# A change to a kernel

A Trainium2 kernel in raw Bass. Each change is traced through the code before it is run; then its result is given, and at the end why.

## The inputs

From the reference program:

~~~python
kernel_name = 'mk_audio_tower_d1_tok_audfeat512_r4_9bf9b0'
~~~

The reference program's inputs, by name, type and shape:

~~~text
x: float32 [32, 256, 64]
L0_tok_kernel: float32 [9, 64, 128]
L0_tok_bias: float32 [128]
L0_attn_in_proj_w: float32 [128, 644]
L0_attn_conv_w: float32 [384, 1, 4]
L0_attn_conv_b: float32 [384]
L0_attn_dt_bias: float32 [4]
L0_attn_A_log: float32 [4]
L0_attn_D_skip: float32 [4]
L0_attn_norm_w: float32 [256]
L0_attn_out_proj_w: float32 [256, 128]
L0_ffn_ln_in_g: float32 [128]
L0_ffn_ln_in_b: float32 [128]
L0_ffn_router_w: float32 [128, 16]
L0_ffn_router_b: float32 [16]
L0_ffn_ew1: float32 [16, 128, 512]
L0_ffn_eb1: float32 [16, 512]
L0_ffn_ew2: float32 [16, 512, 128]
L0_ffn_eb2: float32 [16, 128]
L0_ffn_sw1: float32 [128, 256]
L0_ffn_sb1: float32 [256]
L0_ffn_sw2: float32 [256, 128]
L0_ffn_sb2: float32 [128]
L0_ffn_ff_ln_g: float32 [128]
L0_ffn_ff_ln_b: float32 [128]
L0_ffn_ff_w1: float32 [128, 512]
L0_ffn_ff_b1: float32 [512]
L0_ffn_ff_w2: float32 [512, 128]
L0_ffn_ff_b2: float32 [128]
~~~

## The kernel

This version passes the check below. Parts that the changes do not touch are left out, as marked.

~~~python
import concourse.bass as bass
from concourse import mybir
from collections import namedtuple
from contextlib import ExitStack
Unit = namedtuple("Unit", "u n q")
def skewed(eng, body, units, turns=2):
    def unit(i, c):
        return Unit(turns * i + c, i + c // turns, c % turns)
    body(unit(0, 0), None, None)
    body(unit(0, 1), unit(0, 0), None)
    for c in range(turns):
        body(unit(0, c + 2), unit(0, c + 1), unit(0, c))
# ... lines 13 to 30 left out
def ahead(eng, front, back, units, lead, turns=2):
    def unit(i, c):
        return Unit(turns * i + c, i + c // turns, c % turns)
    def both(i, c):
        back(unit(i, c))
# ... lines 36 to 46 left out
    for c in range(steps, units):
        back(unit(0, c))
def later(eng, counter, value):
    if not isinstance(value, int) or value > 0:
        eng.wait_ge(counter, value)
def audio_tower(nc, x2, tok_kernel, tok_bias, in_proj, conv_w, conv_b, dt_bias, A_log, D_skip, norm_w,
# ... lines 53 to 61 left out
    SEQS, LIN, CIN, TAPS = 32, 256, 64, 9
    L = LIN - TAPS + 1
    F = 128
    CH = L // 2
    UNITS = SEQS // 2
    NCH = 2 * SEQS
    UT = 2 * L
    NH, HD, NS = 4, 64, 64
    DI = NH * HD
    KC = 4
    PADL = KC - 1
# ... lines 73 to 78 left out
    T = SEQS * L
# ... lines 80 to 87 left out
    GROUPS = [range(u, u + 2) for u in range(0, UNITS - 2, 2)] + [range(u, u + 1) for u in (UNITS - 2, UNITS - 1)]
# ... lines 89 to 93 left out
    with ctx:
        def sb(name, shape, dt=fp32):
            return ctx.enter_context(nc.sbuf_tensor(name, shape, dt))
        def sem(name):
            return ctx.enter_context(nc.semaphore(name))
        ident = sb("ident", [128, 128])
        ones_col = sb("ones_col", [128, 1])
        minus_half = sb("minus_half", [128, 8])
        euler = sb("euler", [128, 16])
        eps_row = sb("eps_row", [128, 4])
        keep = sb("keep", [CH, 4 * NH])
        wait_carrier = sb("wait_carrier", [1, 1])
# ... lines 106 to 111 stand in the diff
        d_col = sb("d_col", [128, 2])
        nw = sb("nw", [128, 2])
        scale = sb("scale", [CH, NCH])
        lng = sb("lng", [128, 1])
        lnb = sb("lnb", [128, 1])
        rw = sb("rw", [128, E])
        rb = sb("rb", [CH, E])
        w_s1 = sb("w_s1", [128, DSH])
# ... lines 120 to 144 left out
        ve3 = sb("ve3", [CH, 4])
        rs3 = sb("rs3", [CH, 4])
        ve8 = sb("ve8", [CH, 8])
        rs8 = sb("rs8", [CH, 8])
        zero_src = sb("zero_src", [128, F + 1])
        idx = [sb(f"idx{q}", [128, 16], i32) for q in range(2)]
        seen = sb("seen", [CH, E])
        seen16 = sb("seen16", [CH, E], bf16)
# ... lines 153 to 159 stand in the diff
        def take(parts, *shape):
            n = 1
            for k in shape:
                n *= k
            v = arena[0:parts, pos[0]:pos[0] + n]
            pos[0] += n
            assert pos[0] <= ARENA, pos[0]
            if len(shape) == 2:
                v = v.rearrange("p (a b) -> p a b", b=shape[1])
            if len(shape) == 3:
                v = v.rearrange("p (a b c) -> p a b c", b=shape[1], c=shape[2])
            return v
        def take_pair(name, shape):
            n = 1
            for k in shape[1:]:
                n *= k
            pair = []
            for part in ("hi", "lo"):
                pos[0] += pos[0] % 8 and 8 - pos[0] % 8
                pair.append(nc.alloc_sbuf_tensor_at(f"{name}_{part}", shape, mybir.dt.float32r,
                                                    offset=arena_at + 4 * pos[0]))
                pos[0] += n
                assert pos[0] <= ARENA, pos[0]
            return pair
        pos[0] = 0
        diag2 = take(CH, 2, L)
        w_out = take(128, 2, F)
        persist_end = pos[0]
        x_all = take(128, 2 * SEQS, CIN)
        x_sq = take(128, 2 * SEQS, CIN)
        sq = take(128, 2 * SEQS)
        wsq = take(CH, NCH)
        wnorm = take(CH, NCH)
        small = take(CH, NCH)
        wmix = take(CH, NCH)
# ... lines 195 to 201 stand in the diff
        iota_b = take(128, 2).bitcast(i32)
        setup_end = pos[0]
        pos[0] = persist_end
        L0 = take(CH, NH, L)
        L1 = take(CH, NH, CH)
        M0 = take(CH, NH, L)
        M1 = take(CH, NH, CH)
        Tg = take(128, 2, UT)
        Yg = take(128, 2, UT)
        Sq = take(128, 2, UT)
        Xd = take(CH, 4, DI)
# ... lines 213 to 232 left out
        Z, XT, BT, CT = [None] * 2, [None] * 2, [None] * 2, [None] * 2
        for q in (1, 0):
            free_early_at = pos[0]
            Z[q] = take(128, 2, UT)
            XT[q] = take(128, 2, UT)
            BT[q] = take(64, UT)
            CT[q] = take(64, UT)
        xin = [take(128, 4, 128) for _ in range(2)]
        v_t = take(CH, 4 * F)
        v_b_at = pos[0]
        v_b = take(CH, 4 * F)
        cT = arena[:, v_b_at:v_b_at + UT]
        hn = take(CH, 4, F)
        pos[0] = max(pos[0], setup_end)
# ... lines 247 to 256 stand in the diff
        key = take(CH, 8, E)
        lg2 = take(CH, 8, E)
        pick = arena[0:CH, choosing_at:choosing_at + 16 * E].rearrange("p (g e) -> p g e", e=E)
        oh = take(CH, 8, 2, E)
        slot = take(CH, 8, E)
        k1 = take(CH, 8)
        slot_f = take(CH, 16)
# ... lines 264 to 278 left out
        assert pos[0] <= ARENA
# ... lines 280 to 295 left out
        fhT = take(128, UT)
        FH = take(128, NF, UT)
# ... lines 298 to 301 left out
        psum = ctx.enter_context(nc.psum_tensor("psum", [128, 8, 512], fp32))
# ... lines 303 to 310 left out
        ld_ssm = sem("ld_ssm")
# ... lines 312 to 326 left out
        splits = [(tokw, [v[:, :, :] for v in tokw2]), (w_in, [v[:, :] for v in w_in2]), (w_tap, [v[:, :, :] for v in w_tap2])]
        def rows(v, parts):
            return v.rearrange("(a n) -> a n", a=1).partition_broadcast(parts) if len(v.shape) == 1 else v
        with nc.Block() as block:
            @block.sync
            def _(sp):
                for n in range(XPARTS):
                    g = slice(n * NCH // XPARTS, (n + 1) * NCH // XPARTS)
                    sp.dma_start(x_all[:, g, :], x2[:, 0:CIN].rearrange("(n p) c -> p n c", p=128)[:, g, :])\
                        .then_inc(ld_x[n], 16)
                kw = tok_kernel.rearrange("k c f -> c k f")
                sp.dma_start(tokw[0:64, 0:5, :], kw[:, 0:TAPS:2, :]).then_inc(ld_tok, 16)
# ... lines 339 to 344 stand in the diff
                                 (w_out, out_proj.rearrange("(c p) f -> p c f", p=128))):
                    with nc.allow_non_contiguous_dma(reason="small vectors"):
                        sp.dma_start(dst, src).then_inc(ld_ssm, 16)
            @block.gpsimd
            def _(pool):
                nc.gpsimd.memset(zero_src[:, 0:F], 0.0)
                nc.gpsimd.memset(zero_src[:, F:F + 1].bitcast(i32), NO_ROW).then_inc(zeros_ready, 1)
# ... lines 352 to 381 left out
                        v = band[:, 2 * j + c, :]
                        last = nc.gpsimd.affine_select(out=v, in_=v, compare_op=ALU.is_ge, fill=0.0,
                                                       base=TAPS - 1 - 128 * j + CH * c,
                                                       pattern=[[1, CH]], channel_multiplier=-1)
                last.then_inc(bands_ready, 1)
                nc.gpsimd.affine_select(out=diag2[:, :, 0:CH], in_=diag2[:, :, 0:CH],
                                        compare_op=ALU.not_equal, fill=1.0, base=0,
# ... lines 389 to 395 stand in the diff
                    last = nc.gpsimd.tensor_scalar(a_neg[:, j, :], a_neg[:, 0, :], -1.0, 0.0,
                                                   ALU.mult, ALU.add)
                last.then_inc(a_ready, 1)
            @block.scalar
            def _(act):
                for n in range(XPARTS):
                    g = slice(n * NCH // XPARTS, (n + 1) * NCH // XPARTS)
                    act.wait_ge(ld_x[n], 16)
# ... lines 404 to 410 stand in the diff
                for full, (hi, lo) in splits:
                    nc.scalar.activation(hi, full, ACT.Copy).then_inc(hi_ready, 1)
            @block.tensor
            def _(pe):
                pe.wait_ge(row_squares_ready, 1)
                pe.wait_ge(bands_ready, 1)
                pe.wait_ge(ld_tok, 48)
# ... lines 418 to 425 left out
            def _(dve):
# ... lines 427 to 430 left out
                link(dve, dve_step, nc.vector.memset(wait_carrier[:, :], 0.0))
                nc.vector.memset(keep[0:1, :].rearrange("p (b c h) -> p b c h", b=2, c=2)[:, :, 0, :], 0.0)
                for q in range(2):
                    for part in hnT2[q]:
                        nc.vector.memset(part[:, :, 0:PADL].bitcast(fp32), 0.0)
                for n in range(XPARTS):
                    g = slice(n * NCH // XPARTS, (n + 1) * NCH // XPARTS)
# ... lines 438 to 447 stand in the diff
                    nc.vector.tensor_scalar(w_out[:, c, :], w_out[:, c, :], nw[:, c:c + 1], None, ALU.mult)
                dve.wait_ge(windows_ready, 1)
                nc.vector.tensor_scalar(wsq.rearrange("p (b c) -> p c b", c=2),
                                        psum[0:CH, 0, 0:NCH].rearrange("p (c b) -> p c b", c=2),
                                        0.0, None, ALU.max).then_inc(wsq_ready, 1)
                dve.wait_ge(wnorm_ready, 1)
                nc.vector.tensor_scalar(wmix, wnorm, 1.0, None, ALU.is_lt)
                link(dve, dve_step, nc.vector.tensor_scalar(small, wnorm, TOK_EPS, None, ALU.add))
                link(dve, dve_step, nc.vector.reciprocal(wsq, small))
                link(dve, dve_step, nc.vector.tensor_scalar(small, wmix, -1.0, 1.0, ALU.mult, ALU.add))
                link(dve, dve_step, nc.vector.tensor_tensor(wsq, wsq, small, ALU.mult))
                link(dve, dve_step, nc.vector.tensor_tensor(wsq, wsq, wmix, ALU.add))
                link(dve, dve_step, nc.vector.tensor_scalar(scale[:, :], wsq, LAM, None, ALU.mult))
                for n, (full, (hi, lo)) in enumerate(splits):
                    dve.wait_ge(hi_ready, n + 1)
# ... lines 463 to 469 stand in the diff
                 "lg_ready up_psum up_used ffn_scaled down_psum moe_ready staged mask_ready ranks_psum "
                 "slots_ready idx_ready seen_ready total_psum tail_ready entry_ready entry_psum "
                 "diff_ready gate_ready wload tails_filled")
        s = {n: sem("a_" + n) for n in names.split()}
# ... lines 474 to 480 stand in the diff
        def routed(t):
            return ROUTE_AT.index(t) if t in ROUTE_AT else None
        def routed_before(t):
            return len([m for m in ROUTE_AT if m < t])
        def group_of(u):
            return [u in g for g in GROUPS].index(True)
        def rows_of(u):
            return slice(4 * F * u, 4 * F * (u + 1))
        with nc.Block() as block:
            x2t = x2.rearrange("(n p) c -> p n c", p=128)
            @block.sync
            def _(sp):
                def load(u):
                    later(sp, S.xT_psum, u - 1)
                    sp.dma_start(xin[u % 2], x2t[:, 4 * u:4 * u + 4, :]).then_inc(x_in[u % 2], 16)
                load(0)
                load(1)
                for dst, src in ((lng[:, :], ln_g), (lnb[:, :], ln_b), (rw[:, :], router_w),
# ... lines 499 to 504 left out
                    with nc.allow_non_contiguous_dma(reason="small vectors"):
                        sp.dma_start(dst, src).then_inc(ld_ffn, 16)
                sp.wait_ge(zeros_ready, 1)
                for n in range(SPARE):
                    sp.dma_start(x_slots[E * CAP + n * BLK:E * CAP + (n + 1) * BLK, :], zero_src[:, :])\
                        .then_inc(S.spare_filled, 16)
                for u in range(2, UNITS):
                    load(u)
                w1v = w1.rearrange("p (e h) -> p e h", e=E)
                def first_layers(e0, e1):
# ... lines 515 to 521 stand in the diff
                    .then_inc(S.wload, 16)
                sp.wait_ge(S.yg_ready, 2 * UNITS - 2)
                first_layers(LATE, E)
                sp.wait_ge(S.po_used, UNITS)
                first_layers(0, LATE)
                sp.wait_ge(S.tail_ready, 1)
                for e in range(E):
                    to = sp.value_load(TAIL[0:1, e:e + 1], min_val=0, max_val=E * CAP - BLK)
                    sp.dma_start(x_slots[ds(to, BLK), :], zero_src[:, :]).then_inc(S.tails_filled, 16)
                sp.wait_ge(S.tails_filled, 16 * E)
                sp.wait_ge(S.spare_filled, 16 * SPARE)
                sp.wait_ge(S.wload, 16 * 5)
            @block.tensor
            def _(pe):
                def product(o, stationary, moving, start, stop):
                    nc.tensor.matmul(o, stationary[0], moving[0], start=start, stop=False)
                    nc.tensor.matmul(o, stationary[0], moving[1], start=False, stop=False)
                    return nc.tensor.matmul(o, stationary[1], moving[0], start=False, stop=stop)
# ... lines 540 to 546 left out
                def conv(a, b):
# ... lines 548 to 550 left out
                    for k in range(5):
                        last = product(psum[:, 1, 0:UT], [v[:, k, :] for v in tokw2],
                                       [v[:, :, 2 * k:2 * k + L] for v in xT2], k == 0, k == 4)
# ... lines 554 to 568 left out
                    last.then_inc(S.hnT_psum, 1)
                def dt_projection(b, t):
                    pe.wait_ge(S.hnT_ready, b + 1)
                    pe.wait_ge(S.tanh_done, b + 1)
                    later(pe, S.moe_ready, t - 3)
                    for j in range(4):
                        t0 = PADL + CH * (j % 2)
                        last = product(psum[0:CH, 1, 128 * j:128 * j + 128],
# ... lines 577 to 596 stand in the diff
                    if what == "z":
                        last = product(o, [v[:, part * 128:(part + 1) * 128] for v in w_in2],
                                       [v[:, :, PADL:] for v in hnT2[b % 2]], True, True)
                    else:
                        for w in range(KC):
                            last = product(o, [v[:, w, part * 128:(part + 1) * 128] for v in w_tap2],
# ... lines 603 to 609 stand in the diff
                            col = j * DI + k * 128
                            last = nc.tensor.transpose(psum[0:CH, 5 + col // 512,
                                                            col % 512:col % 512 + 128],
                                                       XT[b % 2][:, k, j * CH:(j + 1) * CH], ident[:, :])
                    last.then_inc(S.px_ready, 1)
                def scores(c, n):
                    w = 2 * c + n
                    if n == 0:
# ... lines 618 to 624 stand in the diff
                    nc.tensor.matmul(psum[0:CH, 4, L:L + CH], BT[c % 2][:, t0 + CH:t0 + L],
                                     CT[c % 2][:, t0 + CH:t0 + L], start=True, stop=True)\
                        .then_inc(S.g_ready, 1)
                def decays(c, n):
                    w = 2 * c + n
                    if n == 0:
                        pe.wait_ge(S.xd_ready, c + 1)
                        pe.wait_ge(S.dec_ready, c + 1)
                    else:
                        pe.wait_ge(S.scan_done, w)
                    for h in range(NH):
                        for k in range(2):
                            col = (h % 2) * L + k * CH
# ... lines 638 to 640 left out
                    last.then_inc(S.pb_ready, 1)
                def mix(c, n):
# ... lines 643 to 648 left out
                    for h in range(NH):
                        p, k = (h % 2) * 64, h // 2
                        o = psum[p:p + 64, 7, k * L:(k + 1) * L]
                        nc.tensor.matmul(o, Xd[:, 2 * n, h * HD:(h + 1) * HD], M0[:, h, :],
                                         start=True, stop=False)
                        last = nc.tensor.matmul(o[:, CH:L], Xd[:, 2 * n + 1, h * HD:(h + 1) * HD],
# ... lines 655 to 671 left out
                def hh_transposes(d, a, t):
# ... lines 673 to 675 left out
                    else:
                        pe.wait_ge(S.hnT_ready, UNITS)
# ... lines 678 to 682 left out
                    last.then_inc(S.hhT_psum, 1)
                def logits(d):
                    if d == 0:
                        pe.wait_ge(ld_ffn, 16 * 15)
                    pe.wait_ge(S.hhT_ready, d + 1)
                    for j in range(4):
                        last = nc.tensor.matmul(psum[0:CH, 0, j * E:(j + 1) * E],
                                                hhT[:, j * CH:(j + 1) * CH], rw[:, :], start=True, stop=True)
# ... lines 691 to 697 stand in the diff
                        nc.tensor.matmul(psum[:, 2 + k, 0:UT], w_s1[:, k * 128:(k + 1) * 128], hhT,
                                         start=True, stop=True).then_inc(S.up_psum, 1)
                def shared_down(d, a, b):
                    if d == 0:
                        pe.wait_ge(S.ffn_scaled, 1)
                    pe.wait_ge(S.up_used, 2 * d + 2)
                    if a is not None:
                        pe.wait_ge(S.tanh_done, a + 1)
                    elif b is not None:
# ... lines 707 to 725 left out
                    nc.tensor.matmul(o, tri[:, :], mask[:, 0:n * E], start=True, stop=False)
                    for g in range(1, n):
                        nc.tensor.matmul(o[:, g * E:n * E], ones_sq[:, 0:CH], mask[:, 0:(n - g) * E],
                                         start=False, stop=False)
                    nc.tensor.matmul(o.rearrange("p (g e) -> p g e", e=E),
                                     ones_sq[:, 0:CH], seen16[:, :].unsqueeze(1).broadcast_to([CH, n, E]),
                                     start=False, stop=True).then_inc(S.ranks_psum, 1)
                for t in range(STEPS):
# ... lines 734 to 742 stand in the diff
                    if a is not None: conv_rows(a)
# ... lines 744 to 754 stand in the diff
                pe.wait_ge(S.seen_ready, len(GROUPS))
                pe.wait_ge(S.lg_ready, UNITS)
                pe.wait_ge(S.moe_ready, UNITS)
                nc.tensor.matmul(psum[:, 0, 0:E], ones_sq[:, :], seen16[:, :], start=True, stop=True)\
                    .then_inc(S.total_psum, 1)
                pe.wait_ge(S.entry_ready, 1)
                pe.wait_ge(S.up_used, 2 * UNITS)
                for n in range(6):
# ... lines 763 to 766 left out
            def _(act):
                def x_copy(a):
                    act.wait_ge(S.xT_psum, a + 1)
                    later(act, S.convT_psum, a)
                    nc.scalar.activation(xT2[0][:, :, :], psum[:, 0, :].rearrange("p (b t) -> p b t", b=2),
                                         ACT.Copy).then_inc(S.x_hi_ready, 1)
                def convT_copy(a):
                    act.wait_ge(S.convT_psum, a + 1)
                    later(act, S.conv_done, a)
                    nc.scalar.activation(cT, psum[:, 1, 0:UT], ACT.Copy).then_inc(S.cT_ready, 1)
                def tanh(a):
                    act.wait_ge(S.conv_done, a + 1)
                    later(act, S.biased, a)
                    for j in range(4):
                        last = nc.scalar.activation(v_t[:, j * F:(j + 1) * F], psum[0:CH, 1, j * F:(j + 1) * F],
                                                    ACT.Tanh, scale=scale[:, 4 * a + j:4 * a + j + 1])
                    last.then_inc(S.tanh_done, 1)
                def relu(a):
                    act.wait_ge(S.biased, a + 1)
# ... lines 786 to 810 stand in the diff
                        later(act, S.pr_ready, c)
                    nc.scalar.activation(Sq[:, :, n * L:(n + 1) * L], Yg[:, :, n * L:(n + 1) * L],
                                         ACT.Square).then_inc(S.sq_ready, 1)
                def hhT_copy(d):
                    if d == 0:
                        act.wait_ge(ld_ffn, 16 * 15)
                    act.wait_ge(S.hhT_psum, d + 1)
                    nc.scalar.activation(hhT, psum[:, 0, 0:UT], ACT.Identity, scale=lng[:, 0:1],
                                         bias=lnb[:, 0:1]).then_inc(S.hhT_ready, 1)
# ... lines 820 to 827 left out
                def shared_silu(d):
                    later(act, S.down_psum, d)
                    for k in range(2):
                        act.wait_ge(S.up_psum, 2 * d + k + 1)
                        nc.scalar.activation(SH[:, k, :], psum[:, 2 + k, 0:UT], ACT.Silu,
                                             bias=b_s1[:, k:k + 1]).then_inc(S.up_used, 1)
                def residual_input(d):
                    act.wait_ge(S.aff_ready, d + 1)
                    for j in range(4):
                        h = Hb[:, 4 * F * d + j * F:4 * F * d + (j + 1) * F]
                        nc.scalar.activation(h, h, ACT.Identity, scale=r1p[:, 4 * d + j:4 * d + j + 1],
# ... lines 839 to 856 stand in the diff
                nc.scalar.activation(LG[:, :], LG[:, :], ACT.Exp, scale=1.0 / TEMP)
                nc.scalar.activation(e2, gsum, ACT.Exp, scale=1.0 / TEMP).then_inc(S.gate_ready, 1)
            @block.gpsimd
            def _(pool):
                last_slot = pool.to_reg(SLOTS - 1)
                def add_bias(a):
                    pool.wait_ge(S.tanh_done, a + 1)
# ... lines 864 to 868 left out
                def exp_of(b):
                    pool.wait_ge(S.nab_ready, b + 1)
                    nc.gpsimd.tensor_tensor(ee, euler[0:CH, :], nab, ALU.pow).then_inc(S.exp_ready, 1)
# ... lines 872 to 876 left out
                def decay_of(b):
                    pool.wait_ge(S.dt_ready, b + 1)
                    later(pool, S.pb_ready, 2 * (b - 1))
                    link(pool, S.pool_link, nc.gpsimd.tensor_tensor(
                        dA, dt[b % 2], a_neg[:, :, :].rearrange("p j h -> p (j h)"), ALU.mult))
                    link(pool, S.pool_link, nc.gpsimd.tensor_tensor(ee2, euler[0:CH, :], dA, ALU.pow))
                    nc.gpsimd.tensor_tensor(dec[b % 2].rearrange("p j h -> p (j h)"), ee2, keep[:, :],
                                            ALU.mult).then_inc(S.dec_ready, 1)
# ... lines 885 to 890 stand in the diff
                                            Z[c % 2][:, :, n * L:(n + 1) * L], ALU.mult)\
                        .then_inc(S.yg_ready, 1)
                def rr_of(c):
                    pool.wait_ge(S.ms_ready, c + 1)
                    nc.gpsimd.tensor_tensor(rr, ms, minus_half[0:CH, 0:4], ALU.pow).then_inc(S.rr_ready, 1)
                def rs8_of(c):
                    pool.wait_ge(S.ve8_ready, c + 1)
# ... lines 898 to 914 left out
                for t in range(STEPS):
                    a, b, c, u, v = at(t, 0), at(t, 1), at(t, 2), at(t, 5), at(t, 6)
                    if b is not None: exp_of(b)
                    if v is not None and v < UNITS - 5: scatter(v, (2, 3))
# ... lines 919 to 923 left out
                    if c == UNITS - 1: scatter(UNITS - 4, (0, 1))
                    if c is not None: rr_of(c)
                    if c == UNITS - 1: scatter(UNITS - 4, (2,))
                    if c is not None: rs8_of(c)
                    if u is not None and u < UNITS - 5: scatter(u, (0, 1))
                    if u == UNITS - 5: scatter(u, range(4))
                scatter(UNITS - 4, (3,))
                for u in range(UNITS - 3, UNITS):
                    scatter(u, range(4))
                for q in range(NXS):
                    pool.wait_ge(scattered[q], 128 * len(range(q, UNITS, NXS)))
            @block.vector
            def _(dve):
                V = nc.vector
                def own(ins):
                    link(dve, S.dve_link, ins)
# ... lines 940 to 943 left out
                def hn_rest(a):
                    dve.wait_ge(S.hn_hi_ready, a + 1)
                    V.tensor_tensor(hnT2[a % 2][1][:, :, PADL:],
                                    psum[:, 0, 0:UT].rearrange("p (b t) -> p b t", b=2),
                                    hnT2[a % 2][0][:, :, PADL:].bitcast(fp32),
# ... lines 949 to 966 left out
                def dt_first(b):
# ... lines 968 to 974 left out
                    later(dve, S.exp_ready, b)
                    V.scalar_tensor_tensor(nab, uu, -1.0, uu, ALU.mult, ALU.min)\
                        .then_inc(S.nab_ready, 1)
                def dt_rest(b):
                    dve.wait_ge(S.exp_ready, b + 1)
# ... lines 980 to 982 left out
                    own(V.tensor_tensor(s2, ss, ss, ALU.mult))
                    own(V.tensor_scalar(pa, s2, 1.0 / 15, None, ALU.mult))
                    src, dst = pa, pb
                    for k in (13, 11, 9, 7, 5, 3):
                        own(V.scalar_tensor_tensor(dst, src, 1.0 / k, s2, ALU.add, ALU.mult))
                        src, dst = dst, src
                    own(V.scalar_tensor_tensor(tt, src, 1.0, ss, ALU.add, ALU.mult))
# ... lines 990 to 995 stand in the diff
                    later(dve, S.y_psum, 2 * b)
                    V.tensor_tensor(Xd.rearrange("p j (h d) -> p (j h) d", d=HD),
                                    psum[0:CH, 5:7, :].rearrange("p k (g d) -> p (k g) d", d=HD),
                                    dt[b % 2].unsqueeze(2).broadcast_to([CH, 4 * NH, HD]),
                                    ALU.mult).then_inc(S.xd_ready, 1)
                def scans(c, n):
                    w = 2 * c + n
                    dve.wait_ge(S.pb_ready, w + 1)
                    for g in range(2):
                        V.tensor_tensor_scan(
                            L0.rearrange("p h t -> p (h t)")[:, g * 2 * L:(g + 1) * 2 * L],
                            psum[0:CH, 5 + g, 0:2 * L], diag2.rearrange("p h t -> p (h t)"),
                            0.0, ALU.mult, ALU.add)
                    for h in range(NH):
                        col = (h % 2) * L + CH
                        last = V.tensor_tensor_scan(L1[:, h, :], psum[0:CH, 5 + h // 2, col:col + CH],
                                                    ident[0:CH, 0:CH], 0.0, ALU.mult, ALU.add)
                    last.then_inc(S.scan_done, 1)
                def decayed_scores(c, n):
                    w = 2 * c + n
                    dve.wait_ge(S.scan_done, w + 1)
                    dve.wait_ge(S.g_ready, w + 1)
                    later(dve, S.y_psum, w)
                    V.tensor_tensor(M0, L0, psum[0:CH, 4, 0:L].unsqueeze(1).broadcast_to([CH, NH, L]),
                                    ALU.mult)
                    V.tensor_tensor(M1, L1, psum[0:CH, 4, L:L + CH].unsqueeze(1)
                                    .broadcast_to([CH, NH, CH]), ALU.mult).then_inc(S.m_ready, 1)
                def skip_add(c, n):
# ... lines 1024 to 1027 left out
                    for k in range(2):
                        last = V.scalar_tensor_tensor(
                            Tg[:, k, n * L:(n + 1) * L], XT[c % 2][:, k, n * L:(n + 1) * L], d_col[:, k:k + 1],
                            psum[:, 7, k * L:(k + 1) * L], ALU.mult, ALU.add)
# ... lines 1032 to 1036 left out
                def mean_squares(c):
                    dve.wait_ge(S.pr_ready, c + 1)
                    V.tensor_scalar(ms, psum[0:CH, 4, 480:484], 1.0 / DI, EPS, ALU.mult, ALU.add)\
# ... lines 1040 to 1133 left out
                for t in range(STEPS):
                    a, b, c, d = at(t, 0), at(t, 1), at(t, 2), at(t, 3)
                    if t == 3:
                        dve.wait_ge(ld_ffn, 16 * 15)
                        V.tensor_scalar(b_s2[:, :], b_s2[:, :], 0.25, None, ALU.mult)
                        V.tensor_scalar(w_s2[:, :, :], w_s2[:, :, :], 0.25, None, ALU.mult)\
                            .then_inc(S.ffn_scaled, 1)
                    m = routed(t)
                    if c is not None: scans(c, 0)
# ... lines 1143 to 1148 stand in the diff
                    if c is not None: skip_add(c, 0); scans(c, 1); decayed_scores(c, 1)
                    if a is not None: stats(a)
                    if d is not None: logits(d)
                    if m is not None: slots(m)
                    if d == UNITS - 1: choose(len(GROUPS) - 1); slots(len(GROUPS) - 1)
                    if c is not None: skip_add(c, 1)
                    if a is not None: norm(a)
                    if b is not None: x_scale(b)
# ... lines 1157 to 1202 left out
        with nc.Block() as block:
            @block.sync
            def _(sp):
                def load(t):
                    row = sp.value_load(TABLE[0:1, ds(t.u + XROW, 1)], min_val=0, max_val=SLOTS - BLK)
                    later(sp, y_stored[t.q], 16 * t.n)
                    sp.dma_start(xb[t.q], x_slots[ds(row, BLK), :]).then_inc(x_here[t.q], 16)
                streamed(sp, load, NBLK, 8)
# ... lines 1211 to 1240 left out
            def _(act):
                def act_up(t):
                    act.wait_ge(X.up_psum, t.u + 1)
                    later(act, X.down_psum, t.u - 1)
                    for k in range(NF):
                        last = nc.scalar.activation(EHT[t.q % 2][:, k * 128:(k + 1) * 128],
                                                    psum[:, 2 + t.q % 2, k * 128:(k + 1) * 128],
                                                    ACT.Silu, bias=w1_blk[t.q % 4][:, DH + k:DH + k + 1])
# ... lines 1249 to 1283 left out
        D = namedtuple("D", names)(*[sem("d_" + n) for n in names.split()])
        y_here = (D.y0, D.y1)
        stored = (D.st0, D.st1)
        with nc.Block() as block:
            outv = out.rearrange("(g p) f -> p g f", p=CH)
            @block.sync
            def _(sp):
                yv = y_tokens.rearrange("(p r) f -> p r f", p=CH)
                def load(u):
                    later(sp, D.mixed, u.u - 1)
                    for p0, p1 in ((0, 112), (112, CH)):
                        sp.dma_start(GY[u.q][p0:p1, :, :], yv[p0:p1, ds(8 * u.u, 8), :])\
                          .then_inc(y_here[u.q], 16)
                def store(u):
                    sp.wait_ge(D.out_ready, u.u + 1)
                    for p0, p1 in ((0, 112), (112, CH)):
                        sp.dma_start(outv[p0:p1, ds(4 * u.u, 4), :],
                                     outb[u.q][p0:p1, :].rearrange("p (j f) -> p j f", f=F))\
                          .then_inc(stored[u.q], 16)
                ahead(sp, load, store, UNITS, 4)
                for q in range(2):
                    sp.wait_ge(stored[q], 32 * (UNITS // 2))
            @block.gpsimd
            def _(pool):
# ... lines 1308 to 1324 left out
                skewed(pool, body, UNITS)
            @block.vector
            def _(dve):
# ... lines 1328 to 1370 left out
                skewed(dve, body, UNITS)
            @block.tensor
            def _(pe):
                def body(a, b, c):
# ... lines 1375 to 1390 left out
                    if b:
                        pe.wait_ge(D.fhT_ready, b.u + 1)
                        for k in range(NF):
                            nc.tensor.matmul(psum[:, 1 + k, 0:UT], w_f1[:, k * 128:(k + 1) * 128], fhT,
                                             start=True, stop=True).then_inc(D.up_psum, 1)
                skewed(pe, body, UNITS)
            @block.scalar
            def _(act):
                def body(a, b, c):
                    if b:
                        act.wait_ge(D.fhT_psum, b.u + 1)
                        later(act, D.up_psum, 4 * b.u)
                        nc.scalar.activation(fhT, psum[:, 0, 0:UT], ACT.Identity, scale=fg[:, 0:1],
                                             bias=fbb[:, 0:1]).then_inc(D.fhT_ready, 1)
# ... lines 1405 to 1407 left out
                        for k in range(NF):
# ... lines 1409 to 1411 left out
                            nc.scalar.activation(FH[:, k, :], psum[:, 1 + k, 0:UT], ACT.Silu,
                                                 bias=b_f1[:, k:k + 1]).then_inc(D.up_used, 1)
                skewed(act, body, UNITS)
def kernel(**inputs):
# ... lines 1416 to 1422 left out
    arrays = {
        "x2": np.concatenate([x, np.concatenate([x[1:], x[:1]], axis=0)], axis=1),
        "tok_kernel": w["L0_tok_kernel"], "tok_bias": w["L0_tok_bias"],
        "in_proj": w["L0_attn_in_proj_w"], "conv_w": w["L0_attn_conv_w"].reshape(384 * 4),
# ... lines 1427 to 1446 left out
~~~

## The check

Each version is built for the chip and then run in the instruction-level simulator with its race detector on. The run must end, and the outputs must be finite and agree with the reference within bounds. A version can fail by a data race, a semaphore race, a deadlock, NaN or inf, wrong values, a read of memory that it has not written, or a refusal by the build. The simulator fills memory that was never written with NaN and refuses most reads of bytes that still belong to an earlier tile. The race detector takes semaphore waits and drains, with what follows from them, as order. Queue order serves between TensorE's matmuls and transposes, except in the row-tile case below; on another engine it does not order a compute instruction's write after an earlier compute instruction's read, whatever the distance. It also counts as data races, when nothing orders them, two engines on one PSUM bank and 32-partition quadrant, reads included; two matmuls from different row tiles of one tiling mode into one bank and quadrant; and two Pool instructions in which different Q7 cores both read or both write the same 16 partitions, the cores being counted from each operand's start partition. A wait on an engine's compute instruction covers its earlier compute instructions. Most reads of SBUF or PSUM bytes last written under another tensor's name are refused, padding included.

## Change 1, to the kernel above

~~~diff
--- before.py
+++ after.py
@@ -106,6 +106,7 @@
         tokb = sb("tokb", [CH, F])
         row_ids = sb("row_ids", [CH, 2 * NCH], i32)
         cb = sb("cb", [128, 3])
+        cw_bc = sb("cw_bc", [128, KC])
         dtb = sb("dtb", [CH, NH])
         a_log = sb("a_log", [CH, NH])
         a_neg = sb("a_neg", [CH, 4, NH])
@@ -153,7 +154,7 @@
         Hb = sb("Hb", [CH, NCH * F])
         MOE = sb("MOE", [CH, UNITS * 512])
         LG = sb("LG", [CH, NCH * E])
-        ARENA = 31560
+        ARENA = 31552
         arena_at = nc.sbuf_base
         arena = sb("arena", [128, ARENA])
         pos = [0]
@@ -195,7 +196,7 @@
         band = take(128, 4, CH)
         cw = take(128, 384 * KC)
         w_in = take(F, 644)
-        w_tap = take(F, KC, 384)
+        w_tap = take(F, KC, 256)
         tokw = take(128, 5, F)
         iota_i = take(128, E).bitcast(i32)
         iota_r = take(128, E).bitcast(i32)
@@ -247,10 +248,11 @@
         xT2 = take_pair("xT", [128, 2, LIN])
         tokw2 = take_pair("tokw", [128, 5, F])
         w_in2 = take_pair("w_in", [F, 644])
-        w_tap2 = take_pair("w_tap", [F, KC, 384])
+        w_tap2 = take_pair("w_tap", [F, KC, 256])
         hnT2 = [take_pair(f"hnT{q}", [128, 2, L + PADL]) for q in range(2)]
         routed_at = pos[0]
         hhT = take(128, UT)
+        bc_sum = take(128, 2, L)
         SH = take(128, 2, UT)
         x_st = [take(128, 4, 2, F + 1) for _ in range(NXS)]
         choosing_at = pos[0]
@@ -339,6 +341,7 @@
                 sp.dma_start(tokw[64:128, 0:4, :], kw[:, 1:TAPS:2, :]).then_inc(ld_tok, 16)
                 sp.dma_start(tokb[:, :], rows(tok_bias, CH)).then_inc(ld_tok, 16)
                 for dst, src in ((w_in, in_proj), (cw, rows(conv_w, 128)), (cb[:, :], conv_b),
+                                 (cw_bc[:, :], conv_w[256 * KC:384 * KC].rearrange("(p k) -> p k", k=KC)),
                                  (dtb[:, :], rows(dt_bias, CH)), (a_log[:, :], rows(A_log, CH)),
                                  (d_col[0:64, :], rows(D_skip[0:4:2], 64)),
                                  (d_col[64:128, :], rows(D_skip[1:4:2], 64)), (nw[:, :], norm_w),
@@ -389,7 +392,7 @@
                                         pattern=[[0, 2], [-1, CH]], channel_multiplier=1)
                 nc.gpsimd.affine_select(out=tri[:, :], in_=tri[:, :], compare_op=ALU.is_ge, fill=1.0,
                                         base=0, pattern=[[-1, CH]], channel_multiplier=1)
-                pool.wait_ge(ld_ssm, 16 * 9)
+                pool.wait_ge(ld_ssm, 16 * 10)
                 link(pool, pool_step, nc.gpsimd.tensor_tensor(a_neg[:, 0, :], euler[0:CH, 0:NH], a_log[:, :],
                                                               ALU.pow))
                 for j in range(3, -1, -1):
@@ -404,7 +407,7 @@
                     nc.scalar.activation(x_sq[:, g, :], x_all[:, g, :], ACT.Square).then_inc(squares_ready, 1)
                 act.wait_ge(wsq_ready, 1)
                 nc.scalar.activation(wnorm, wsq, ACT.Sqrt).then_inc(wnorm_ready, 1)
-                act.wait_ge(ld_ssm, 16 * 9)
+                act.wait_ge(ld_ssm, 16 * 10)
                 act.wait_ge(ld_tok, 48)
                 act.wait_ge(tokw_padded, 1)
                 act.wait_ge(folded, 1)
@@ -438,10 +441,10 @@
                     dve.wait_ge(squares_ready, n + 1)
                     last = nc.vector.tensor_reduce(sq[:, g], x_sq[:, g, :], AX.X, ALU.add)
                 last.then_inc(row_squares_ready, 1)
-                dve.wait_ge(ld_ssm, 16 * 9)
+                dve.wait_ge(ld_ssm, 16 * 10)
                 cwv = cw.rearrange("p (c k) -> p k c", k=KC)
                 for k in range(KC):
-                    last = nc.vector.tensor_tensor(w_tap[:, k, :], w_in[:, DI:DI + 384], cwv[:, k, :],
+                    last = nc.vector.tensor_tensor(w_tap[:, k, :], w_in[:, DI:DI + 256], cwv[:, k, 0:256],
                                                    ALU.mult)
                 last.then_inc(folded, 1)
                 for c in range(2):
@@ -463,7 +466,7 @@
                     nc.vector.tensor_tensor(lo, full, hi.bitcast(fp32), ALU.subtract)
         names = ("x_in0 x_in1 xT_psum hn_hi_ready xT_ready x_hi_ready convT_psum cT_ready conv_done tanh_done biased h_ready "
                  "stats_ready rstd_ready hn_ready hnT_psum hnT_ready pd_ready dtu_ready ip_ready ip_used "
-                 "nab_ready exp_ready dt_ready dec_ready px_ready xd_ready g_ready pb_ready scan_done "
+                 "bc_psum bc_begun bc_used bct_ready nab_ready exp_ready dt_ready dec_ready px_ready xd_ready g_ready pb_ready scan_done "
                  "m_ready y_psum t_ready yg_ready sq_ready sq_summed po_ready pr_ready ms_ready rr_ready "
                  "po_used dve_link pool_link "
                  "spare_filled st_zeroed ve8_ready rs8_ready xst_ready aff_ready hhT_psum hhT_ready lg_psum "
@@ -474,7 +477,7 @@
         S = namedtuple("S", s)(**s)
         x_in = (S.x_in0, S.x_in1)
         scattered = [sem(f"scattered{q}") for q in range(NXS)]
-        chunks = (("z", 0, 3), ("x", 0, 2), ("x", 1, 2), ("z", 1, 3), ("bc", 2, 3))
+        chunks = (("x", 0, 2), ("x", 1, 2), ("z", 0, 3), ("z", 1, 3))
         STEPS = UNITS + 6
         def at(t, lag):
             return t - lag if 0 <= t - lag < UNITS else None
@@ -515,7 +518,7 @@
                     sp.dma_start(w1v[:, e0:e1, 0:DH], ew1[e0:e1].rearrange("e d h -> d e h")).then_inc(S.wload, 16)
                     sp.dma_start(w1v[:, e0:e1, DH + NF:EW], rows(eb2[e0:e1].rearrange("e f -> (e f)"), 128)
                                  .rearrange("p o (e f) -> p (o e) f", f=F)).then_inc(S.wload, 16)
-                sp.wait_ge(S.ip_ready, 5 * UNITS)
+                sp.wait_ge(S.ip_ready, 4 * UNITS)
                 sp.wait_ge(S.pd_ready, UNITS)
                 sp.dma_start(w2.rearrange("p (n d) -> p n d", d=F),
                              ew2.rearrange("e h d -> (e h) d").rearrange("(n p) d -> p n d", p=128))\
@@ -577,20 +580,22 @@
                                        [v[:, j // 2, t0:t0 + CH] for v in hnT2[b % 2]],
                                        [v[:, 516:644] for v in w_in2], True, True)
                     last.then_inc(S.pd_ready, 1)
+                def bc_projection(b):
+                    later(pe, S.ip_used, 4 * b)
+                    product(psum[:, 3, 0:UT], [v[:, 512:640] for v in w_in2],
+                            [v[:, :, PADL:] for v in hnT2[b % 2]], True, True).then_inc(S.bc_psum, 1)
                 def projection(b, k, d):
                     what, part, bank = chunks[k]
                     if k == 0:
-                        later(pe, S.ip_used, 5 * b)
-                    if k == 1:
-                        later(pe, S.ip_used, 5 * b - 2)
+                        later(pe, S.ip_used, 4 * b - 2)
                         if d is not None:
                             later(pe, S.up_used, 2 * d - 1)
+                    if k == 1:
+                        pe.wait_ge(S.ip_used, 4 * b + 1)
                     if k == 2:
-                        pe.wait_ge(S.ip_used, 5 * b + 2)
+                        pe.wait_ge(S.bc_used, b + 1)
                     if k == 3:
-                        pe.wait_ge(S.ip_used, 5 * b + 1)
-                    if k == 4:
-                        pe.wait_ge(S.ip_used, 5 * b + 4)
+                        pe.wait_ge(S.ip_used, 4 * b + 3)
                         if d is not None:
                             pe.wait_ge(S.up_used, 2 * d + 2)
                     o = psum[:, bank, 0:UT]
@@ -603,7 +608,7 @@
                                            [v[:, :, w:w + L] for v in hnT2[b % 2]], w == 0, w == KC - 1)
                     last.then_inc(S.ip_ready, 1)
                 def x_rows(b):
-                    pe.wait_ge(S.ip_used, 5 * b + 3)
+                    pe.wait_ge(S.ip_used, 4 * b + 2)
                     later(pe, S.scan_done, 2 * b)
                     for j in range(4):
                         for k in range(2):
@@ -618,7 +623,7 @@
                         later(pe, S.ms_ready, c)
                     else:
                         pe.wait_ge(S.m_ready, w)
-                    pe.wait_ge(S.ip_used, 5 * c + 5)
+                    pe.wait_ge(S.bct_ready, c + 1)
                     t0 = n * L
                     nc.tensor.matmul(psum[0:CH, 4, 0:L], BT[c % 2][:, t0:t0 + CH], CT[c % 2][:, t0:t0 + L],
                                      start=True, stop=True)
@@ -691,7 +696,7 @@
                     last.then_inc(S.lg_psum, 1)
                 def shared_up(d, b):
                     if b is not None:
-                        pe.wait_ge(S.ip_used, 5 * b + 4)
+                        pe.wait_ge(S.ip_used, 4 * b + 3)
                     else:
                         later(pe, S.up_used, 2 * d)
                     for k in range(2):
@@ -734,9 +739,9 @@
                     a, b, c, d = at(t, 0), at(t, 1), at(t, 2), at(t, 3)
                     m = routed(t)
                     if c is not None: scores(c, 0); decays(c, 0)
-                    if b is not None: dt_projection(b, t); projection(b, 0, None)
+                    if b is not None: dt_projection(b, t); bc_projection(b)
                     if a is not None: x_transposes(a)
-                    if b is not None: projection(b, 1, d)
+                    if b is not None: projection(b, 0, d)
                     if a is not None: conv(a, b)
                     if d is not None: hh_transposes(d, a, t)
                     if c is not None: mix(c, 0)
@@ -744,11 +749,11 @@
                     if c is not None: scores(c, 1); decays(c, 1)
                     if m is not None: ranks(m, d)
                     if d is not None: logits(d)
-                    if b is not None: projection(b, 2, None); projection(b, 3, None); x_rows(b)
+                    if b is not None: projection(b, 1, None); projection(b, 2, None); x_rows(b)
                     if d is not None: shared_up(d, b)
                     if d == UNITS - 1: ranks(len(GROUPS) - 1, d)
                     if c is not None: mix(c, 1)
-                    if b is not None: projection(b, 4, d)
+                    if b is not None: projection(b, 3, d)
                     if c is not None: output(c)
                     if d is not None: shared_down(d, a, b)
                     if a is not None: hn_transposes(a, d, t)
@@ -786,25 +791,31 @@
                     nc.scalar.activation(Hb[:, rows_of(a)], v_b, ACT.Relu).then_inc(S.h_ready, 1)
                 def hnT_copy(a):
                     act.wait_ge(S.hnT_psum, a + 1)
-                    later(act, S.ip_ready, 5 * (a - 1))
+                    later(act, S.ip_ready, 4 * (a - 1))
                     nc.scalar.activation(hnT2[a % 2][0][:, :, PADL:],
                                          psum[:, 0, 0:UT].rearrange("p (b t) -> p b t", b=2),
                                          ACT.Copy).then_inc(S.hn_hi_ready, 1)
                 def silu(b, k):
-                    act.wait_ge(S.ip_ready, 5 * b + k + 1)
+                    act.wait_ge(S.ip_ready, 4 * b + k + 1)
                     if k == 0:
                         later(act, S.yg_ready, 2 * (b - 1))
                     what, part, bank = chunks[k]
                     i = psum[:, bank, 0:UT]
                     if what == "z":
                         nc.scalar.activation(Z[b % 2][:, part, :], i, ACT.Silu).then_inc(S.ip_used, 1)
-                    elif what == "x":
+                    else:
                         nc.scalar.activation(XT[b % 2][:, part, :], i, ACT.Silu, bias=cb[:, part:part + 1])\
                             .then_inc(S.ip_used, 1)
-                    else:
-                        nc.scalar.activation(BT[b % 2], i[0:64, :], ACT.Silu, bias=cb[0:64, 2:3])
-                        nc.scalar.activation(CT[b % 2], i[64:128, :], ACT.Silu, bias=cb[64:128, 2:3])\
-                            .then_inc(S.ip_used, 1)
+                def bc_begin(b):
+                    act.wait_ge(S.bc_psum, b + 1)
+                    later(act, S.bct_ready, b)
+                    nc.scalar.activation(bc_sum.rearrange("p b t -> p (b t)"), psum[:, 3, 0:UT], ACT.Identity,
+                                         scale=cw_bc[:, KC - 1:KC], bias=cb[:, 2:3]).then_inc(S.bc_begun, 1)
+                def bc_silu(b):
+                    act.wait_ge(S.bc_used, b + 1)
+                    i = bc_sum.rearrange("p b t -> p (b t)")
+                    nc.scalar.activation(BT[b % 2], i[0:64, :], ACT.Silu)
+                    nc.scalar.activation(CT[b % 2], i[64:128, :], ACT.Silu).then_inc(S.bct_ready, 1)
                 def square(c, n):
                     act.wait_ge(S.yg_ready, 2 * c + n + 1)
                     if n == 0:
@@ -839,18 +850,19 @@
                                              bias=nmr[:, 4 * d + j:4 * d + j + 1])
                 for t in range(STEPS):
                     a, b, c, d = at(t, 0), at(t, 1), at(t, 2), at(t, 3)
+                    if b is not None: bc_begin(b)
+                    if a is not None: x_copy(a)
                     if b is not None: silu(b, 0)
-                    if a is not None: x_copy(a)
-                    if b is not None: silu(b, 1)
                     if d is not None: stage(d)
+                    if b is not None: bc_silu(b)
                     if a is not None: convT_copy(a)
                     if d is not None: hhT_copy(d)
                     if a is not None: tanh(a); relu(a)
                     if c is not None: square(c, 0)
-                    if b is not None: silu(b, 2); silu(b, 3)
+                    if b is not None: silu(b, 1); silu(b, 2)
                     if d is not None: shared_silu(d)
                     if c is not None: square(c, 1)
-                    if b is not None: silu(b, 4)
+                    if b is not None: silu(b, 3)
                     if d is not None: residual_input(d)
                     if a is not None: hnT_copy(a)
                 act.wait_ge(S.diff_ready, 1)
@@ -885,6 +897,7 @@
                 def gate(c, n):
                     pool.wait_ge(S.t_ready, 2 * c + n + 1)
                     if n == 0:
+                        pool.wait_ge(S.ip_used, 4 * c + 4)
                         later(pool, S.po_ready, c)
                         later(pool, S.sq_ready, 2 * c)
                     nc.gpsimd.tensor_tensor(Yg[:, :, n * L:(n + 1) * L], Tg[:, :, n * L:(n + 1) * L],
@@ -990,6 +1003,16 @@
                     own(V.tensor_scalar(qq, uu, 0.0, None, ALU.max))
                     V.scalar_tensor_tensor(dt[b % 2], tt, 2.0, qq, ALU.mult, ALU.add)\
                         .then_inc(S.dt_ready, 1)
+                def bc_taps(b):
+                    dve.wait_ge(S.bc_begun, b + 1)
+                    u = psum[:, 3, 0:UT].rearrange("p (b t) -> p b t", b=2)
+                    for back in range(1, KC):
+                        o = bc_sum[:, :, back:]
+                        last = V.scalar_tensor_tensor(o, u[:, :, 0:L - back], cw_bc[:, KC - 1 - back:KC - back], o,
+                                                      ALU.mult, ALU.add)
+                        if back < KC - 1:
+                            own(last)
+                    last.then_inc(S.bc_used, 1)
                 def x_scale(b):
                     dve.wait_ge(S.px_ready, b + 1)
                     dve.wait_ge(S.dt_ready, b + 1)
@@ -1143,6 +1166,7 @@
                     if b is not None: dt_first(b)
                     if a is not None: x_rest(a)
                     if c is not None: decayed_scores(c, 0)
+                    if b is not None: bc_taps(b)
                     if d is not None: normed(d)
                     if m is not None: choose(m)
                     if b is not None: dt_rest(b)
~~~

### Trace

1. Hunks in order.
 - SBUF: new `cw_bc` [128,4]; `ARENA` drops by 8 words; `w_tap` and the `w_tap2` pair go from 384 to 256 columns; new `bc_sum` of 2*248 words.
 - Loads: one more DMA on `ld_ssm`; three waits go from 144 to 160; the fold covers 256 columns.
 - Semaphores: `bc_psum bc_begun bc_used bct_ready` are new. `chunks` becomes x0, x1 (bank 2), z0, z1 (bank 3). Counts of `ip_ready`/`ip_used` go from 5 to 4 per unit.
 - PE: `bc_projection` into bank 3; the waits of `projection`, `x_rows`, `scores` and `shared_up` are recast; the order changes.
 - ACT: `bc_begin` and `bc_silu`, with a new order. Pool: `gate` waits `ip_used`. DVE: `bc_taps`.

2. Loads. The list now holds w_in, cw, cb, cw_bc, dtb, a_log, two d_col, nw, w_out = 10, so 160 is the full sum on all three engines. `cw_bc` is read by ACT and DVE in the next block, and both waited for 160 in this one. Its row p is channel 256+p with 4 taps, matching `cw`'s "(c k)" order. The write precedes every read.

3. Space. `cw_bc` takes 16 bytes a partition; the arena gives back 32. Before the pairs, setup ends near 13.7K words: 752+8192+64+256+496+1536+644+1024+640 plus iotas. The main layout reaches 752+2976+2976+1024+5952+2560 = 16240, so the max is unaffected. After it, the pairs shrink by 2*4*128 = 1024 and `bc_sum` adds 496, a net of -528 against -8. The main layout fits. The placement of `w1` and `w2` relative to `routed_at` is in left-out lines, so nothing is claimed about it.

4. Arithmetic. Old tap w used `hnT[w:w+L]` with weight k=w, and three leading zeros. So w=3 is shift 0, and shift `back` has weight 3-back. `bc_begin` uses `cw_bc[:,3:4]` plus the bias; `bc_taps` uses 2, 1, 0 for back 1, 2, 3 with `u[:, :, 0:L-back]` onto `o = bc_sum[:, :, back:]`. For back=3 both operands are [128,2,245]. The first columns get no term, equal to the zero pad, per sequence. Stationary columns 512:640 are z(256)+x(256) onward, so B and C. The bias is inside the sum, so the bare Silu is right. Values agree.

5. Legality. Each tap has one PSUM input, one SBUF input, an SBUF scalar and an SBUF output. The Trainium skill's PSUM page allows one tensor input from PSUM. UT=496 fits a bank. `CT` is read from `bc_sum` partitions 64:128 and written at 0:64, the same shift as before. Nothing is refused here.

6. `bc_sum` hazards. Does anything overlap? `bc_begin` waits `bct_ready` b (last reads done), then increments `bc_begun`. `bc_taps` waits that; taps 1 and 2 go through `own`, so tap 3 reads settled data. `bc_used` then frees `bc_silu`. The ACT read and DVE reads of bank 3 are ordered by `bc_begun`, closing the bank conflict question.

7. Bank 3 on PE, b=0: bc is written with no wait; z0 waits `bc_used` 1; z1 waits `ip_used` 3. For b=7: bc waits `ip_used` 28, which is `silu(6,3)`. `shared_up(5,7)` waits 31, x1 and z0 both read. z1 then waits `up_used` 12, both shared reads done. At the next step bc again waits 32.

8. Bank 2, b=7, d=5: x0 waits `ip_used` 26 (x1 of unit 6) and `up_used` 9, the k=0 read of unit 4. x1 waits 29. `x_rows` waits 30, covering both x halves in `XT`. The counts match the new chunk order.

9. Tail, t=17: b is None, c=15, d=14. `shared_up(14,None)` waits only `up_used` 28, while `silu(15,3)` may still read bank 3. Formerly `scores(15,0)` waited for the last `ip_used`; now it waits for `bct_ready` 16, which `silu(15,3)` follows. Is the write to bank 3 unordered? `logits(14)` stands earlier on PE and waits `hhT_ready` 15, raised by ACT's `hhT_copy(14)` of step 17, behind `silu(15,3)` of step 16. A wait on an engine's compute instruction covers its earlier compute instructions, so this is ordered.

10. Lost coverage elsewhere. `gate(c,0)` reads `Z`, and z1 is no longer implied by `scores`; the added `pool.wait_ge(S.ip_used, 4 * c + 4)` supplies it (64 for c=15). `skip_add` reads `XT`, ordered by `x_rows`, `px_ready` and `x_scale`. `scores` reads `BT`/`CT`, ordered by `bct_ready`, whose increment on the CT instruction covers the BT one.

11. Reuse of pairs. `silu(b,0)` waits `yg_ready` 2(b-1), both gates of b-2, which frees `Z` and `XT`. `bc_silu(b)` follows it on ACT; those gates stand behind `t_ready`, `y_psum`, `m_ready` and `g_ready` of b-2, so `BT`/`CT` are free as well. `hnT_copy(a)` waits `ip_ready` 4(a-1); the fourth projection of a-2 follows its bc product on PE.

12. Deadlock, middle step. PE: scores, decays, dt, bc (needs ACT's previous step), x transposes, x0. ACT: `bc_begin`, `x_copy`, `silu(b,0)`, `stage`, `bc_silu`. DVE reaches `bc_taps` after `x_rest(a)` (needs `x_copy`) and `decayed_scores(c,0)` (needs early PE work). None needs `bc_silu`. `convT_copy` then releases `conv_rows`, and the PE waits for `silu(b,0)` and `bc_used` both stand behind that. `shared_silu` comes before `silu(b,3)`, as z1 requires. `gate(c,0)` needs `silu(c,3)` of the step before. No cycle. `stage`'s own waits are in left-out lines, but it stood before `convT_copy` already.

13. SP: `ip_ready` 64 is the new total, reached by `projection(15,3)`, after every bc read of `w_in2`.

14. Weighing. The riskiest access is bank 3 in `shared_up(14,None)` against `silu(15,3)`; `pe.wait_ge(S.hhT_ready, d + 1)` in `logits` closes it. What remains is the unseen placement of the weights over a shorter pair region. The forecast is a pass.

Verdict before the run: it passes the check (chance of passing: 80 in 100).

### Result

The version passed the check. It also gave the right result on a Trainium2 chip.

## Why change 1 passed

A near version failed with a data race:

~~~text
RaceCondition: Single-core race (core 0)
READ(arena) without proper synchronization with prior op WRITE(arena) which is Activation instruction #400, but this READ is only synchronized with Activation instructions through #399.
Prior Instruction I-4400 : ACT Activation wait:S[a_ip_ready]>=64 out=[dt.float32@arena_set+8480:[[31552, 128], [1, 496]]] in=[dt.float32@psum_set+1536:[[4096, 128], [1, 496]], 0, 1, 0] func=ActivationFunctionType.Silu  update:S[a_ip_used]++1
[cut]
~~~

From that version to this one:

~~~diff
--- before.py
+++ after.py
@@ -898,4 +898,5 @@
                     pool.wait_ge(S.t_ready, 2 * c + n + 1)
                     if n == 0:
+                        pool.wait_ge(S.ip_used, 4 * c + 4)
                         later(pool, S.po_ready, c)
                         later(pool, S.sq_ready, 2 * c)
~~~

The tight place is `Z`. The old `scores` waited on the unit's full `ip_used` count, so `t_ready` implied both halves of `Z` were written. Now `scores` waits `bct_ready`, which `bc_silu` raises before `silu(b, 3)` writes the second half. `pool.wait_ge(S.ip_used, 4 * c + 4)` in `gate` restores that order.

The near version lacks only this line. Its message names the write: Activation I-4400, waiting `a_ip_ready` at 64 and reading psum at +1536. That is 4*15+3+1 and bank 3, so `silu(15, 3)`. The reader is not named. It is likely `gate(15, 0)` reading `Z[1]`, since only that wait differs and its value is 64.

Earlier units appear covered by another path. `bc_taps(c + 1)` stands before `skip_add(c, 0)` on DVE and waits for `bc_begin(c + 1)`, which follows `silu(c, 3)` on ACT. At c=15 there is no next unit, so that path is gone.

The rule comes from the check's text and the message: two conflicting accesses by compute instructions, TensorE's matmuls and transposes among themselves aside except in the row-tile case, need an order from semaphore waits or drains, with what follows from them, and a wait on an engine's compute instruction covers that instruction and its earlier compute instructions, not later ones. Here that cover stopped at #399, one short of #400.

The trace in hindsight. The forecast was right. Step 10 decided it: `Z` is no longer implied by `scores`, and the added wait supplies it, 4*15+4 = 64. The ordering steps hold. One total in step 3 is short: the message puts the write to the second half of `Z[1]` at arena word 8480, while the sum in step 3 gives 752+2976+2976+1024+496 = 8224, so 256 words taken in left-out lines are missing from its 16240. Its conclusion that the setup region does not set the maximum still stands. Step 14 ranked bank 3 in `shared_up(14,None)` as the riskiest access. That one was closed by `logits`, while the near version's run puts the narrow spot at the write in `silu(15, 3)`, likely against `gate`. Step 10 did not say why c=15 is the exposed unit. Step 3 left the placement of `w1` and `w2` open and step 12 left the waits of `stage` open; both lie in left-out lines, and the pass settles both.

To carry over. When one wait on a late counter is replaced by a wait on an earlier event, list every buffer the old count covered and find a new order for each reader, testing the last unit, where no following unit's work supplies the order by chance.
